# A change to a kernel

A Trainium2 kernel in raw Bass. Each change is traced through the code before it is run; then its result is given, and at the end why.

## The inputs

From the reference program:

~~~python
kernel_name = 'mk_conv_seq_d1_conv_nhwc512_08b3f2'
_drawn_inputs = setup_inputs
def setup_inputs(seed: int = 0):
    np.random.seed(seed)
    _w = jnp.asarray
    def _rec_inputs():
        import jax
        import jax.numpy as jnp
        _gk = jax.random.key(seed)
        x = 7.22e-05 + 1 * jax.random.normal(jax.random.fold_in(_gk, 1), (16, 32, 32, 512), jnp.float32)
        return x
    x = _rec_inputs()
    def _L0_conv_setup():
        import jax, jax.numpy as jnp
        import numpy as np
        CH = 512
        HEADS = 8
        HEAD_CH = 64
        HIDDEN = HEADS * HEAD_CH
        GROUPS = 32
        EPS = 1e-05
        def group_norm(x, scale, offset):
            b, h, w, c = x.shape
            xg = x.reshape(b, h, w, GROUPS, c // GROUPS)
            mean = jnp.mean(xg, axis=(1, 2, 4), keepdims=True)
            var = jnp.var(xg, axis=(1, 2, 4), keepdims=True)
            xg = (xg - mean) * jax.lax.rsqrt(var + EPS)
            return xg.reshape(b, h, w, c) * scale + offset
        key = jax.random.key(seed)
        ks = jax.random.split(key, 6)
        x = jax.random.normal(ks[0], (16, 32, 32, CH), dtype=jnp.float32)
        gn_scale = jnp.ones((CH,), dtype=jnp.float32)
        gn_offset = jnp.zeros((CH,), dtype=jnp.float32)
        w_qkv = jax.random.normal(ks[1], (CH, 3 * HIDDEN), dtype=jnp.float32) * 0.02
        w_out = jax.random.normal(ks[2], (HIDDEN, CH), dtype=jnp.float32) * 0.02
        b_out = jax.random.normal(ks[3], (CH,), dtype=jnp.float32) * 0.02
        return {'x': x, 'gn_scale': gn_scale, 'gn_offset': gn_offset, 'w_qkv': w_qkv, 'w_out': w_out, 'b_out': b_out}
    _L0_conv_all = _L0_conv_setup()
    _L0_conv_in = {k: v for k, v in _L0_conv_all.items() if k in ('gn_scale', 'gn_offset', 'w_qkv', 'w_out', 'b_out', )}
    del _L0_conv_all
    return {
        "x": x,
        "L0_conv_gn_scale": _L0_conv_in["gn_scale"],
        "L0_conv_gn_offset": _L0_conv_in["gn_offset"],
        "L0_conv_w_qkv": _L0_conv_in["w_qkv"],
        "L0_conv_w_out": _L0_conv_in["w_out"],
        "L0_conv_b_out": _L0_conv_in["b_out"],
    }
def setup_inputs(seed=0):
    import zlib
    import numpy as np
    out = dict(_drawn_inputs(seed))
    spreads = {'L0_conv_gn_scale': (1.0, 0.6), 'L0_conv_gn_offset': (0.0, 0.742)}
    factors = {'L0_conv_b_out': 3.014}
    for name, (base, spread) in spreads.items():
        noise = np.random.default_rng([zlib.crc32(name.encode()), seed]).standard_normal(out[name].shape)
        drawn = base * np.exp(spread * noise) if base else spread * noise
        out[name] = jnp.asarray(drawn.astype(out[name].dtype))
    for name, factor in factors.items():
        out[name] = (out[name] * factor).astype(out[name].dtype)
    return out
~~~

## The kernel

This version passes the check below. Parts that the changes do not touch are left out, as marked.

~~~python
import numpy as np
import concourse.bass as bass
from concourse import mybir
from contextlib import ExitStack
F32, F16, I32 = mybir.dt.float32, mybir.dt.float16, mybir.dt.int32
ACT = mybir.ActivationFunctionType
ALU = mybir.AluOpType
AX = mybir.AxisListType
P = 128
B, TOK, CH = 16, 1024, 512
HEADS, HD = 8, 64
GROUP = 16
EPS = 1e-5
CC = CH // P
TB = TOK // P
HALF = 512
VW = 130
LO = HD + 1
PV_COLS = 3 * (LO + HD) + LO
UNITS = 64
TOP = 2.0 ** 14
ROWC = 2.0 ** 15
PLACED, PLACED_LOW = 2 * 16, 16
SHIFT_UP = 8 * float(np.log(2.0))
EXPONENT = 0x7F800000
RSQRT_GUESS = float(0x5F3759DF)
NEWTON = 3
PIECES = 2 * CC
NORMED_MAX = float(GROUP * TOK) ** 0.5
Q_SCALE, K_SCALE, V_SCALE = 3, 4, 5
Q_HI, Q_LO, K_HI, K_LO = range(4)
DVE_STEPS = 3
COEF_STEPS = 5
TOP_LEAD = 8
def head_slot(pair, hh):
    return (pair % 2) * 2 + hh
def rows_of(hh):
    return slice(hh * HD, hh * HD + HD)
def v_slot(head):
    return head + 4 if head < 4 else head - 4
def unit_max(step, u, last=False):
    head, qb = divmod(16 * step + u + TOP_LEAD, TB)
    return [] if last and head == HEADS else [("max", head // 2 % 4, head % 2, qb)]
def unit_shift(step, u, last=False):
    return [2 * head_of(step, u) + qb // 4 for _, pair, hh, qb in unit_max(step, u, last) if qb % 4 == 3]
def head_of(step, u):
    return (16 * step + u + TOP_LEAD) // TB
def unit_stats(step, u, last=False):
    kind = {(0, 15): "mean", (1, 3): "var"}.get((step, u))
    return [(kind,)] if kind and not last else []
def stats_before(step, u, last=False):
    return unit_stats(step, u - 1, last) if u > 0 else unit_stats(step - 1, 15, last) if step > 0 else []
JOBS = [["qk"] * 3 + ["out"] * 4 + ["qk"], ["qk"] * 3 + ["out"] * 4 + ["qk"],
        ["qk"] * 3 + ["v"] * 4 + ["qk"], ["qk"] * 3 + ["v"] * 4 + ["qk"]]
def unit_job(step, u, first=False, last=False):
    j = u // 2
    kind = JOBS[step][j]
    if kind == "qk":
        ahead, n = divmod(j + 1, 8)
        use = ("qk", (step + 1 + ahead) % 4, "qk"[n % 2], n // 2)
        return [] if last and next_image(use, step) else [use]
    if kind == "out":
        return [] if first else [("out", j - 3 + 4 * step)]
    return [] if last else [("v", j - 3 + 4 * (step - 2))]
def next_image(use, step):
    return use[0] == "v" or (use[0] == "qk" and step >= 2 and use[1] < 2)
def job_before(step, u, first=False, last=False):
    return unit_job(step, u - 1, first, last) if u % 2 == 0 and u > 0 else []
def unit_part(step, u, last=False):
    return [("part", u % TB, u // TB)] if last and step == 3 else []
TURNS = {(0, 1): ("xt", 0), (0, 3): ("xt", 1), (0, 4): ("ot", 3), (0, 5): ("xt", 2), (0, 8): ("xt", 3),
         (2, 0): ("ot", 0), (2, 8): ("ot", 1), (3, 4): ("ot", 2)}
def unit_turn(step, u, first=False, last=False):
    use = TURNS.get((step, u))
    if use is None or (last and use[0] == "xt") or (first and step == 0 and use[0] == "ot"):
        return []
    return [use]
def turn_late(step, u):
    return (step, u) == (0, 5)
def maxima_first(u):
    return u % 4 == 2
def ring_of(first=False, last=False):
    ring = []
    for v in range(UNITS):
        ring += [("score", v)] + unit_turn(v // 16, v % 16, first, last)
    return ring
BN_AT = {(0, 5): (0, 2), (0, 7): (4, 6), (0, 11): (1, 3), (0, 13): (5, 7)}
AGGREGATE_AT, NEWTON_AT = (0, 14), (1, 5)
Z_AT = [(1, 8), (1, 10), (1, 13), (1, 15), (2, 2), (2, 5), (2, 7), (2, 10)]
TANH_AT = [(1, 9), (1, 11), (1, 14), (2, 0), (2, 3), (2, 6), (2, 8), (2, 11)]
SILU_FROM = (1, 10)
BIAS_AT = {(3, 0): 0, (3, 2): 1, (3, 5): 2, (3, 6): 3}
LATE_BIAS_AT = {(1, 0): 4, (1, 2): 5, (1, 6): 6, (1, 8): 7}
def silu_ops(step, u):
    n = 16 * step + u - 16 * SILU_FROM[0] - SILU_FROM[1]
    first = 3 * (n // 2) + 2 * (n % 2)
    return [divmod(k, 4) for k in range(first, first + 2 - n % 2) if 0 <= k < 4 * PIECES]
def image_of_tops(b, step, u):
    return b + (16 * step + u + TOP_LEAD) // (8 * HEADS)
def image_of(use, b, step):
    if use[0] == "xt" or next_image(use, step):
        return b + 1
    if use[0] == "out" or (use[0] == "ot" and step == 0):
        return b - 1
    return b
JOBS_PROLOGUE = [("qk", 0, "qk"[i % 2], i // 2) for i in range(4)] + [("v", t) for t in range(TB)] + [("qk", 1, "q", 0)]
PROLOGUE = ([("mean",), ("var",)] + JOBS_PROLOGUE[:4]
            + [use for t in range(TB) for use in [("v", t)] + ([("max", 0, 0, t - 2)] if t >= 2 else [])]
            + [JOBS_PROLOGUE[-1], ("max", 0, 0, 6), ("max", 0, 0, 7)])
TOPS = ("max", "mean", "var")
IMAGE_JOBS = [x for s in range(4) for u in range(0, 16, 2) for x in unit_job(s, u)]
HI_PARTS = ("qk", "v")
class Count:
    PER_IMAGE = {"side": len(IMAGE_JOBS), "hi": sum(x[0] in HI_PARTS for x in IMAGE_JOBS),
                 "top": HEADS * TB + 2}
    def __init__(self, side=0, hi=0, top=0, ring=0, mark=None):
        self.side, self.hi, self.top, self.ring = side, hi, top, ring
        self.mark = dict(mark or {"qk": 0, "v": 0})
    def passed(self, use):
        if use[0] in TOPS:
            self.top = self.top + 1
            return
        self.side = self.side + 1
        self.hi = self.hi + (use[0] in HI_PARTS)
        if use[0] in self.mark:
            self.mark[use[0]] = self.side
    def next_slot(self):
        slot = self.ring % 2
        self.ring = self.ring + 1
        return slot
    def later(self, images):
        n = {name: images * per for name, per in self.PER_IMAGE.items()}
        return Count(self.side + n["side"], self.hi + n["hi"], self.top + n["top"], self.ring,
                     {kind: at + n["side"] for kind, at in self.mark.items()})
assert len(ring_of()) % 2 == 0 and B % 2 == 0
def wait(eng, sem, count):
    if not isinstance(count, int) or count > 0:
        eng.wait_ge(sem, count)
def conv_attention(nc, x, gamma, beta, w_qkv, w_out, b_out, out):
    x_blocks = x.rearrange("b h w c -> (b h w) c").rearrange("(n p) c -> n p c", p=P)
    out_blocks = out.rearrange("b h w c -> (b h w) c").rearrange("(n p) c -> n p c", p=P)
    ctx = ExitStack()
    with ctx:
        def sb(name, shape, dt):
            return ctx.enter_context(nc.sbuf_tensor(name, shape, dt))
        def ps(name, shape, dt):
            return ctx.enter_context(nc.psum_tensor(name, shape, dt))
        def sem(name):
            return ctx.enter_context(nc.semaphore(name))
        ident32 = sb("ident32", [P, P], F32)
        group_mean = sb("group_mean", [P, P], F32)
        gam = sb("gam", [P, CC], F32)
        bet = sb("bet", [P, CC], F32)
        bias = sb("bias", [P, CH], F32)
        wq = sb("wq", [P, 2, CC, 3 * CH], F16)
        wo = sb("wo", [P, 2, CC, CH], F16)
        red = sb("red", [P, 8], F32)
        red_w = sb("red_w", [P, CC], F32)
        top = sb("top", [P, 8], F32)
        pw = sb("pw", [P, 8], F32)
        sc = sb("sc", [P, 8], F32)
        inv = sb("inv", [P, 8], F32)
        tot = sb("tot", [P, 8], F32)
        cns = sb("cns", [P, 4], F32)
        absg = sb("absg", [P, CC], F32)
        absb = sb("absb", [P, CC], F32)
        bound = sb("bound", [P, CC], F32)
        bound16 = sb("bound16", [P, CC], F16)
        X = sb("X", [P, 2, CC, TOK], F32)
        xn = X[:, :, :, :].rearrange("p a c n -> p (a c n)").bitcast(F16).rearrange(
            "p (a c h j n) -> p a c h j n", a=2, c=CC, h=2, j=2)
        x_in = sb("x_in", [P, 2, CH], F32)
        z = sb("z", [P, 2, HALF], F32)
        th = sb("th", [P, 2, HALF], F32)
        st = sb("st", [P, CC, 12], F32)
        mv = sb("mv", [P, CC, 2], F32)
        gn = sb("gn", [P, 17, CC], F32)
        gmean, dev, dev2, vd, veps, half_v, three_halves, half_bits, root, a_c, ma_c, b_c, ah, bh, az, bz, one_half = (
            gn[:, i, :] for i in range(17))
        nt = sb("nt", [P, 2, CC], F32)
        QK = sb("QK", [P, 4, TOK], F16)
        QK1 = sb("QK1", [P, 4, 2, TOK], F16)
        QK2 = sb("QK2", [P, 4, 2, TOK], F16)
        V = sb("V", [P, TB, 12, VW], F16)
        mx = sb("mx", [P, 2, TB], F32)
        ms = sb("ms", [P, 2, TB], F16)
        P32 = sb("P32", [P, 2, 2 * HALF], F32)
        Ph = sb("Ph", [P, 4, 2 * HALF], F16)
        Pl = sb("Pl", [P, 4, 2 * HALF], F16)
        pv_sum = sb("pv_sum", [P, 2, 4, HD], F32)
        den = sb("den", [P, 2, 4], F32)
        O32 = sb("O32", [P, 2, TB, P], F32)
        OT = sb("OT", [P, 2, CC, TOK], F16)
        res = sb("res", [P, 4, CH], F32)
        res_end = X[:, 0, :, :].rearrange("p c n -> p (c n)").rearrange("p (t n) -> p t n", t=TB)
        w_stage = V[:, :, :, :].rearrange("p t h c -> p (t h c)")[:, 0:2 * CC * 3 * CH].bitcast(F32).rearrange(
            "p (c n) -> p c n", c=CC)
        wo_stage = P32[:, :, :].rearrange("p a b -> p (a b)").rearrange("p (c n) -> p c n", c=CC)
        w_abs = X[:, 1, :, :].rearrange("p c n -> p (c n)").bitcast(F16)[:, 0:CC * 3 * CH].rearrange(
            "p (c n) -> p c n", c=CC)
        x_first = [x_in[:], z[:], th[:], Ph[:, 0:2, :].rearrange("p a n -> p (a n)").bitcast(F32).rearrange(
            "p (t c) -> p t c", t=2)]
        rows = nc.dram_tensor("shift_rows", (2, HALF), F16, kind="Internal").ap()
        ST = ps("ST", [P, 2, 2 * HALF], F32)
        PV = ps("PV", [P, 512], F32)
        SD = ps("SD", [P, 512], F32)
        TP = ps("TP", [P, 2 * HALF], F32)
        bound_psum = ST[:, :, :].rearrange("p a (b n) -> p (a b) n", n=512)
        w_loaded = [sem(f"w_loaded{c}") for c in range(CC)]
        wo_loaded = sem("wo_loaded")
        gn_loaded = sem("gn_loaded")
        bias_loaded = sem("bias_loaded")
        w_scaled = sem("w_scaled")
        wq_lo_ready = sem("wq_lo_ready")
        wo_ready = sem("wo_ready")
        v_free = sem("v_free")
        const_ready = sem("const_ready")
        maxima_in = sem("maxima_in")
        maxima_out = sem("maxima_out")
        setup_step = sem("setup_step")
        w_abs_ready = sem("w_abs_ready")
        bound_out = sem("bound_out")
        setup_done = sem("setup_done")
        x_loaded = [sem(f"x_loaded{i}") for i in range(TB // 2)]
        xt_filled = sem("xt_filled")
        xt_out = sem("xt_out")
        ot_filled = sem("ot_filled")
        ot_hi = sem("ot_hi")
        ot_lo = sem("ot_lo")
        res_loaded = [sem(f"res_loaded{i}") for i in range(4)]
        res_end_loaded = [sem(f"res_end_loaded{half}") for half in range(2)]
        res_biased = sem("res_biased")
        stored = [sem(f"stored{i}") for i in range(4)]
        side_filled = sem("side_filled")
        placed = [sem(f"placed{i}") for i in range(2)]
        placed_low = [sem(f"placed_low{i}") for i in range(2)]
        side_hi = sem("side_hi")
        side_drained = sem("side_drained")
        top_filled = sem("top_filled")
        top_drained = sem("top_drained")
        bn_done = sem("bn_done")
        chan_stats = sem("chan_stats")
        dve_step = sem("dve_step")
        dev_ready = sem("dev_ready")
        guess_ready = sem("guess_ready")
        newton_step = sem("newton_step")
        coef_step = sem("coef_step")
        coef_ready = sem("coef_ready")
        silu_ready = sem("silu_ready")
        xn_f32 = sem("xn_f32")
        silu_step = sem("silu_step")
        xn_hi = sem("xn_hi")
        xn_lo = sem("xn_lo")
        v_moved = sem("v_moved")
        shift_ready = sem("shift_ready")
        shift_row = [sem(f"shift_row{half}") for half in range(2)]
        shift_placed = [sem(f"shift_placed{half}") for half in range(2)]
        scores_ready = sem("scores_ready")
        exp_done = sem("exp_done")
        lo_dve = sem("lo_dve")
        lo_pool = sem("lo_pool")
        pv_done = sem("pv_done")
        pv_out = sem("pv_out")
        o_normed = sem("o_normed")
        def wait_placed(eng, pairs):
            for hh in range(2):
                wait(eng, placed[hh], PLACED * pairs)
                wait(eng, placed_low[hh], PLACED_LOW * pairs)
        def prologue_bank(cnt):
            return PV[:] if cnt.side % 2 else SD[:]
        def end_bank(t):
            return (TP[:, 0:HALF], TP[:, HALF:], SD[:])[t % 3]
        block = ctx.enter_context(nc.Block())
        @block.sync
        def _(sp):
            for i in range(TB // 2):
                src = x_blocks[2 * i:2 * i + 2].rearrange("o p c -> p o c")
                sp.dma_start(x_first[i], src).then_inc(x_loaded[i], 16)
                if i == 0:
                    for dst, values in ((gam, gamma), (bet, beta)):
                        sp.dma_start(dst[:], values.rearrange("(c p) -> p c", p=P), allow_slow_non_contiguous=True
                                     ).then_inc(gn_loaded, 16)
            for c in range(CC):
                sp.dma_start(w_stage[:, c], w_qkv[bass.ts(c, P)]).then_inc(w_loaded[c], 16)
            sp.dma_start(wo_stage, w_out.rearrange("(c p) n -> p c n", p=P)).then_inc(wo_loaded, 16)
            sp.dma_start(bias[:], b_out.rearrange("(o c) -> o c", o=1).to_broadcast([P, CH])
                         ).then_inc(bias_loaded, 16)
            def load_x(image, i):
                src = x_blocks[bass.ds(sp.snap(image * TB + 2 * i), 2)].rearrange("o p c -> p o c")
                wait(sp, xt_filled, 4 * image + i)
                sp.dma_start(x_in[:], src).then_inc(x_loaded[i], 16)
            def load_res(image, t):
                src = x_blocks[bass.ds(sp.snap(image * TB + t), 1)].rearrange("o p c -> p (o c)")
                wait(sp, stored[t % 4], 32 * image + 16 * (t // 4))
                sp.dma_start(res[:, t % 4, :], src).then_inc(res_loaded[t % 4], 16)
            def load_end(half):
                blocks = slice((B - 1) * TB + 4 * half, (B - 1) * TB + 4 * half + 4)
                sp.dma_start(res_end[:, 4 * half:4 * half + 4], x_blocks[blocks].rearrange("o p c -> p o c")
                             ).then_inc(res_end_loaded[half], 16)
            def store_end(t, drained):
                dst = out_blocks[(B - 1) * TB + t:(B - 1) * TB + t + 1].rearrange("o p c -> p (o c)")
                sp.wait_ge(side_drained, drained)
                sp.dma_start(dst, res_end[:, t]).then_inc(stored[t % 4], 16)
            def store(image, t, drained):
                dst = out_blocks[bass.ds(sp.snap(image * TB + t), 1)].rearrange("o p c -> p (o c)")
                wait(sp, side_drained, drained)
                sp.dma_start(dst, res[:, t % 4, :]).then_inc(stored[t % 4], 16)
            def place(pair, cnt):
                sp.wait_ge(side_drained, cnt.mark["qk"])
                for hh in range(2):
                    r, other, slot = rows_of(hh), rows_of(1 - hh), head_slot(pair, hh)
                    for dst, src in ((QK1[r, slot], QK[r, Q_HI:4:K_HI - Q_HI]),
                                     (QK1[other, slot], QK[r, Q_HI:4:K_LO - Q_HI])):
                        sp.dma_start(dst, src).then_inc(placed[hh], 16)
                for hh in range(2):
                    r, slot = rows_of(hh), head_slot(pair, hh)
                    sp.dma_start(QK2[r, slot], QK[r, Q_LO:K_HI + 1]).then_inc(placed_low[hh], 16)
            def place_shift(b, n):
                head, half = n // 2 % HEADS, n % 2
                pair, hh = head // 2, head % 2
                sp.wait_ge(shift_ready, 2 * HEADS * b + n + 1)
                sp.dma_start(rows[half].rearrange("(p j) -> p j", j=4), ms[:, hh, 4 * half:4 * half + 4]
                             ).then_inc(shift_row[half], 16)
                sp.wait_ge(shift_row[half], 16 * HEADS * b + 16 * (n // 2) + 16)
                sp.dma_start(QK2[rows_of(1 - hh), head_slot(pair, hh), 0, bass.ts(half, HALF)],
                             rows[half:half + 1].to_broadcast([HD, HALF])).then_inc(shift_placed[half], 16)
            def move_v(b):
                sp.wait_ge(pv_done, UNITS * b + 1)
                sp.dma_start(V[:, :, 0:4, :], V[:, :, 8:12, :]).then_inc(v_moved, 16)
            def step(b, s, cnt, first=False, last=False):
                for u in range(16):
                    for use in unit_part(s, u, last):
                        cnt.passed(use)
                    if u % 2 == 0:
                        for use in unit_job(s, u, first, last):
                            cnt.passed(use)
                    if s == 0 and not last:
                        if u == 0 and first:
                            load_x(b + 1, 0)
                        if u in (1, 3, 5):
                            load_x(b + 1, (1, 3, 5).index(u) + 1)
                    if s == 0 and u == 12:
                        move_v(b)
                    if s == 1 and u == 0 and not first:
                        load_res(b - 1, 7)
                    if s == 2 and u == 4:
                        for t in range(0 if last else 4):
                            load_res(b, t)
                    if last and s in (1, 2) and u == 2:
                        load_end(s - 1)
                    if u == 5 and not (last and s == 3):
                        place((s + 1) % 4, cnt)
                    if s == 3 and u == 14 and not isinstance(b, int):
                        load_x(b + 2, 0)
                    for n in unit_shift(s, u, last):
# ... lines 356 to 392 left out
        def _(pool):
# ... lines 394 to 437 left out
            def low_xn(image, par, i):
                c, half = i % CC, i // CC
                pool.wait_ge(xn_hi, PIECES * image + i + 1)
                nc.gpsimd.tensor_tensor(xn[:, par, c, half, 1], z[:, i % 2], xn[:, par, c, half, 0],
                                        ALU.subtract).then_inc(xn_lo, 1)
            def silu(image, par, i, op):
                c, half = i % CC, i // CC
                n = 3 * PIECES * (image - 1) + 3 * i
                if op == 0:
                    pool.wait_ge(silu_ready, PIECES * image + i + 1)
                    nc.gpsimd.tensor_tensor(th[:, i % 2], z[:, i % 2], th[:, i % 2], ALU.mult).then_inc(silu_step, 1)
                if op == 1:
# ... lines 450 to 459 left out
            def add_bias(image, t):
                pool.wait_ge(res_loaded[t % 4], 32 * image + 16 * (t // 4) + 16)
                nc.gpsimd.tensor_tensor(res[:, t % 4, :], res[:, t % 4, :], bias[:], ALU.add
                                        ).then_inc(res_biased, 1)
            def add_bias_end(t):
                pool.wait_ge(res_end_loaded[t // 4], 16)
                nc.gpsimd.tensor_tensor(res_end[:, t], res_end[:, t], bias[:], ALU.add).then_inc(res_biased, 1)
            def low_probs(b, v):
                pool.wait_ge(exp_done, UNITS * b + v + 1)
                wait(pool, pv_done, UNITS * b + v - 3)
                nc.gpsimd.tensor_tensor(Pl[:, v % 4, HALF:], P32[:, v % 2, HALF:], Ph[:, v % 4, HALF:], ALU.subtract
                                        ).then_inc(lo_pool, 1)
            def normalise(b, half):
                pool.wait_ge(pv_out, 16 * b + half + 1)
                pair, hh, q = half // 4 % 4, half // 2 % 2, half % 2
                if hh == q == 0:
                    wait(pool, ot_filled, 4 * b + half // 4 - 1)
                nc.gpsimd.tensor_tensor(O32[:, pair % 2, 4 * q:4 * q + 4, rows_of(hh)],
                                        pv_sum[:, half % 2],
                                        den[:, half % 2, :].unsqueeze(2).to_broadcast([P, 4, HD]), ALU.mult
                                        ).then_inc(o_normed, 1)
            def step(b, s, par, first=False, last=False):
                for u in range(16):
                    v = 16 * s + u
                    if not (first and v == 0):
                        low_probs(b, v - 1)
                    if v % 4 == 3 and not (first and v == 3):
                        normalise(b, v // 4 - 1)
                    if (s, u) == NEWTON_AT and not last:
                        newton(b + 1)
                        coefficients(b + 1)
                    for i, op in [] if last else silu_ops(s, u):
                        silu(b + 1, 1 - par, i, op)
                    if (s, u) in BIAS_AT and not last:
                        add_bias(b, BIAS_AT[s, u])
                    if last and s == 2 and u >= TB:
                        add_bias_end(u - TB)
                    if (s, u) in LATE_BIAS_AT and not first:
                        add_bias(b - 1, LATE_BIAS_AT[s, u])
            newton(0)
            coefficients(0)
            for i in range(PIECES):
                low_xn(0, 0, i)
            pool.wait_ge(bias_loaded, 16)
# ... lines 504 to 522 left out
        def _(act):
# ... lines 524 to 538 left out
            def turned(use, image, par, cnt):
                slot = cnt.next_slot()
                if use[0] == "xt":
                    act.wait_ge(xt_filled, 4 * image + use[1] + 1)
                    nc.scalar.activation(X[:, par, :, bass.ts(use[1], 2 * P)],
                                         ST[:, slot].rearrange("p (c n) -> p c n", c=CC), ACT.Copy
                                         ).then_inc(xt_out, 1)
                else:
                    act.wait_ge(ot_filled, 4 * image + use[1] + 1)
                    nc.scalar.activation(OT[:, 0, use[1], :], ST[:, slot], ACT.Copy).then_inc(ot_hi, 1)
            def silu_z(image, par, i):
                c, tokens = i % CC, bass.ts(i // CC, HALF)
                act.wait_ge(coef_ready, image + 1)
                wait(act, xn_lo, PIECES * image + i - 1)
                nc.scalar.activation(z[:, i % 2], X[:, par, c, tokens], ACT.Identity, scale=az[:, c:c + 1],
                                     bias=bz[:, c:c + 1])
            def silu_tanh(image, par, i):
                c, tokens = i % CC, bass.ts(i // CC, HALF)
                wait(act, xn_lo, PIECES * image + i - 1)
                nc.scalar.activation(th[:, i % 2], X[:, par, c, tokens], ACT.Tanh, scale=ah[:, c:c + 1],
                                     bias=bh[:, c:c + 1]).then_inc(silu_ready, 1)
            def exponentials(b, v, cnt):
                slot = cnt.next_slot()
                act.wait_ge(scores_ready, UNITS * b + v + 1)
                wait(act, lo_dve, UNITS * b + v - 1)
                wait(act, lo_pool, UNITS * b + v - 1)
                nc.scalar.activation(P32[:, v % 2, :], ST[:, slot, :], ACT.Exp, scale=cns[:, 0:1])
                wait(act, pv_done, UNITS * b + v - 3)
                nc.scalar.activation(Ph[:, v % 4, :], ST[:, slot, :], ACT.Exp, scale=cns[:, 0:1]
                                     ).then_inc(exp_done, 1)
            def step(b, s, par, cnt, first=False, last=False):
                for u in range(16):
# ... lines 571 to 574 left out
                    for use in unit_turn(s, u, first, last):
                        turned(use, image_of(use, b, s), 1 - par, cnt)
                    if (s, u) in TANH_AT and not last:
                        silu_tanh(b + 1, 1 - par, TANH_AT.index((s, u)))
                    if (s, u) in Z_AT and not last:
                        silu_z(b + 1, 1 - par, Z_AT.index((s, u)))
                for use in unit_job(s, 15, first, last):
                    side(use, image_of(use, b, s), cnt)
# ... lines 583 to 586 left out
            nc.scalar.activation(w_abs, w_stage, ACT.Abs, scale=sc[:, 0:1]).then_inc(w_abs_ready, 1)
            for n, use in enumerate([None] * PIECES + JOBS_PROLOGUE):
                if use is None:
                    silu_z(0, 0, n)
                    silu_tanh(0, 0, n)
                    if n < PIECES - 3:
                        continue
                    use = JOBS_PROLOGUE[n - PIECES + 3]
                elif n < PIECES + 3:
                    continue
                if use == JOBS_PROLOGUE[0]:
# ... lines 598 to 620 left out
        def _(dve):
            steps = [0]
            def then(ins):
                steps[0] += 1
                ins.then_inc(setup_step, 1)
                dve.wait_ge(setup_step, steps[0])
            def scale_of(dst, inverse, size):
                n = size.shape[1]
                then(nc.vector.tensor_scalar(size, size, 1e-30, None, ALU.max))
                then(nc.vector.tensor_scalar(pw[:, 0:n].bitcast(I32), size.bitcast(I32), EXPONENT, None,
                                             ALU.bitwise_and))
                then(nc.vector.tensor_scalar(inverse, pw[:, 0:n], 1.0 / TOP, None, ALU.mult))
                then(nc.vector.reciprocal(dst, inverse))
            def side(use, image, cnt, bank=SD[:]):
                kind = use[0]
                dve.wait_ge(side_filled, cnt.side + 1)
                if kind in HI_PARTS:
                    dve.wait_ge(side_hi, cnt.hi + 1)
                if kind == "qk":
                    _, pair, which, half = use
                    cols = bass.ts(half, HALF)
                    wait_placed(dve, 4 * image + pair)
                    hi, lo, col = (Q_HI, Q_LO, Q_SCALE) if which == "q" else (K_HI, K_LO, K_SCALE)
                    nc.vector.scalar_tensor_tensor(out=QK[:, lo, cols], in0=bank, scalar=sc[:, col:col + 1],
                                                   in1=QK[:, hi, cols], op0=ALU.mult,
                                                   op1=ALU.subtract).then_inc(side_drained, 1)
                if kind == "v":
                    wait(dve, v_moved, 16 * image)
                    nc.vector.scalar_tensor_tensor(
                        out=V[:, use[1], 4:12, LO:LO + HD], in0=bank.rearrange("p (h d) -> p h d", d=HD),
                        scalar=sc[:, V_SCALE:V_SCALE + 1], in1=V[:, use[1], 4:12, 1:LO],
                        op0=ALU.mult, op1=ALU.subtract).then_inc(side_drained, 1)
                if kind == "out":
                    dve.wait_ge(res_biased, TB * image + use[1] + 1)
                    nc.vector.scalar_tensor_tensor(out=res[:, use[1] % 4, :], in0=SD[:],
# ... lines 656 to 658 left out
            def part(use, cnt, bank=SD[:]):
                _, t, n = use
                dve.wait_ge(side_filled, cnt.side + 1)
                if n == 0:
                    dve.wait_ge(res_biased, TB * (B - 1) + t + 1)
                else:
                    dve.wait_ge(side_drained, cnt.side + 1 - TB)
                nc.vector.scalar_tensor_tensor(out=res_end[:, t], in0=bank, scalar=cns[:, 1:2], in1=res_end[:, t],
                                               op0=ALU.mult, op1=ALU.add).then_inc(side_drained, 1)
                cnt.passed(use)
            def low_output(pair, image, slot):
                dve.wait_ge(ot_filled, 4 * image + pair + 1)
                dve.wait_ge(ot_hi, 4 * image + pair + 1)
                nc.vector.tensor_tensor(OT[:, 1, pair, :], ST[:, slot], OT[:, 0, pair, :], ALU.subtract
                                        ).then_inc(ot_lo, 1)
            def shifts(hh, half, cnt):
                blocks = slice(4 * half, 4 * half + 4)
                dve.wait_ge(top_drained, cnt.top)
                nc.vector.tensor_scalar(ms[:, hh, blocks], mx[:, hh, blocks], cns[:, 3:4], -1.0 / (HD * ROWC),
                                        ALU.subtract, ALU.mult).then_inc(shift_ready, 1)
            def top_use(use, image, cnt):
                dve.wait_ge(top_filled, cnt.top + 1)
                if use[0] == "mean":
                    n = DVE_STEPS * image
                    nc.vector.tensor_copy(gmean, TP[:, 0:CC]).then_inc(top_drained, 1)
# ... lines 684 to 688 left out
                    nc.vector.tensor_tensor(vd, dev2, mv[:, :, 1], ALU.add).then_inc(dev_ready, 1)
                elif use[0] == "var":
                    n = DVE_STEPS * image + 2
                    nc.vector.tensor_scalar(veps, TP[:, 0:CC], EPS, None, ALU.add
# ... lines 693 to 706 left out
            def channel_stats(image, par, i):
                c, half = i // 2, i % 2
                dve.wait_ge(xt_out, 4 * image + 2 * half + 2)
                stats = nc.vector.bn_stats(st[:, c, 6 * half:6 * half + 6], X[:, par, c, bass.ts(half, HALF)])
                if i == 7:
                    stats.then_inc(bn_done, 1)
            def aggregate(image):
                for c in range(CC):
                    aggr = nc.vector.bn_aggr(mv[:, c, :], st[:, c, :])
                aggr.then_inc(chan_stats, 1)
                dve.wait_ge(chan_stats, image + 1)
            def silu(image, par, i):
                c, half = i % CC, i // CC
                dve.wait_ge(silu_ready, PIECES * image + i + 1)
                nc.vector.scalar_tensor_tensor(out=z[:, i % 2], in0=th[:, i % 2], scalar=1.0, in1=z[:, i % 2],
                                               op0=ALU.add, op1=ALU.mult).then_inc(xn_f32, 1)
                dve.wait_ge(xn_f32, PIECES * image + i + 1)
                nc.vector.tensor_copy(xn[:, par, c, half, 0], z[:, i % 2]).then_inc(xn_hi, 1)
            def low_probs(b, v):
                dve.wait_ge(exp_done, UNITS * b + v + 1)
                wait(dve, pv_done, UNITS * b + v - 3)
                nc.vector.tensor_tensor(Pl[:, v % 4, 0:HALF], P32[:, v % 2, 0:HALF], Ph[:, v % 4, 0:HALF],
                                        ALU.subtract).then_inc(lo_dve, 1)
            def sums(b, half):
                dve.wait_ge(pv_done, UNITS * b + 4 * half + 4)
                wait(dve, o_normed, 16 * b + half - 1)
                both = PV[:, 0:3 * (LO + HD)].rearrange("p (q c) -> p q c", q=3)[:, :, 1:]
                nc.vector.reciprocal(den[:, half % 2, :], PV[:, 0:PV_COLS:LO + HD])
                nc.vector.tensor_copy(pv_sum[:, half % 2, 3, :], PV[:, 3 * (LO + HD) + 1:PV_COLS])
                nc.vector.tensor_reduce(pv_sum[:, half % 2, 0:3, :], both.rearrange("p q (j d) -> p q d j", j=2), AX.X,
                                        ALU.add).then_inc(pv_out, 1)
            def step(b, s, par, cnt, first=False, last=False):
                turned = []
                for u in range(16):
                    v = 16 * s + u
                    if (s, u) == AGGREGATE_AT and not last:
                        dve.wait_ge(bn_done, b + 2)
                    for use in stats_before(s, u, last):
                        top_use(use, b + 1, cnt)
                    if v % 4 == 2 and not (first and v == 2):
                        sums(b, v // 4 - 1)
                    for use in job_before(s, u, first, last):
# ... lines 749 to 751 left out
                    for use, slot in turned:
                        low_output(use[1], image_of(use, b, s), slot)
                    if not (first and v == 0):
                        low_probs(b, v - 1)
                    for use in unit_max(s, u, last):
# ... lines 757 to 759 left out
                    turned = [(use, slot) for use, slot in turned if use[0] == "ot"]
                    if not last:
                        if (s, u) in BN_AT:
                            for i in BN_AT[s, u]:
                                channel_stats(b + 1, 1 - par, i)
                        if (s, u) == AGGREGATE_AT:
                            aggregate(b + 1)
                for use in unit_part(s, 15, last):
# ... lines 768 to 782 left out
            def w_maximum(c):
                dve.wait_ge(w_loaded[c], 16)
                then(nc.vector.tensor_reduce(red_w[:, c:c + 1], w_stage[:, c], AX.X, ALU.max,
                                             apply_absolute_value=True))
            def w_low(section):
                cols = bass.ts(section, CH)
                nc.vector.scalar_tensor_tensor(out=wq[:, 1, :, cols], in0=w_stage[:, :, cols], scalar=sc[:, 0:1],
                                               in1=wq[:, 0, :, cols], op0=ALU.mult, op1=ALU.subtract
                                               ).then_inc(wq_lo_ready, 1)
# ... lines 792 to 805 left out
            w_maximum(2)
            top_use(("mean",), 0, cnt)
            w_maximum(3)
            top_use(("var",), 0, cnt)
            then(nc.vector.tensor_reduce(red[:, 0:1], red_w[:], AX.X, ALU.max))
            dve.wait_ge(wo_loaded, 16)
# ... lines 812 to 878 left out
        def _(pe):
            PASSES = [(c, i, j) for c in range(CC) for i, j in ((0, 0), (0, 1), (1, 0))]
            def three_passes(bank, stationary, moving, part):
                for c, i, j in PASSES if part is None else PASSES[:6] if part == 0 else PASSES[6:]:
                    ins = nc.tensor.matmul(bank, stationary(i, c), moving(j, c),
                                           start=(c == 0 and i + j == 0), stop=(c == CC - 1 and i == 1))
                return ins
            def top_use(use, image, cnt):
                wait(pe, top_drained, cnt.top)
                if use[0] == "max":
# ... lines 889 to 892 left out
                    for kh in range(2):
                        ins = nc.tensor.matmul(TP[:, bass.ts(kh, HALF)],
                                               QK1[:, slot, 0, qb // 4 * HALF + qb % 4:(qb // 4 + 1) * HALF:4],
                                               QK1[:, slot, 1, bass.ts(kh, HALF)], start=True, stop=True)
                if use[0] == "mean":
                    pe.wait_ge(chan_stats, image + 1)
                    ins = nc.tensor.matmul(TP[:, 0:CC], group_mean[:], mv[:, :, 0], start=True, stop=True)
                if use[0] == "var":
                    pe.wait_ge(dev_ready, image + 1)
                    ins = nc.tensor.matmul(TP[:, 0:CC], group_mean[:], vd, start=True, stop=True)
                ins.then_inc(top_filled, 1)
                cnt.passed(use)
            def side(use, image, par, cnt, part=None, bank=SD[:], banks=1):
                kind = use[0]
                if part != 1:
                    wait(pe, side_drained, cnt.side + 1 - banks)
                if kind in ("qk", "v") and part != 1:
                    half = use[3] if kind == "qk" else use[1] // 4
                    pe.wait_ge(xn_lo, PIECES * image + CC * (half + 1))
                if kind == "qk":
                    _, pair, which, half = use
                    col = pair * P + (0 if which == "q" else CH)
                    ins = three_passes(bank, lambda i, c: wq[:, i, c, col:col + P],
                                       lambda j, c: xn[:, par, c, half, j], part)
                if kind == "v":
                    half, block = divmod(use[1], TB // 2)
                    ins = three_passes(bank, lambda i, c: xn[:, par, c, half, i, bass.ts(block, P)],
                                       lambda j, c: wq[:, j, c, 2 * CH:3 * CH], part)
                if kind == "out":
                    if part != 1:
                        pe.wait_ge(ot_lo, 4 * image + 4)
# ... lines 924 to 929 left out
            def part(use, cnt, bank=SD[:], banks=1):
                _, t, n = use
                pairs = ((0, 1), (2,), (3,))[n]
                pe.wait_ge(side_drained, cnt.side + 1 - banks)
                pe.wait_ge(ot_lo, 4 * (B - 1) + pairs[-1] + 1)
                for c in pairs:
                    for i, j in ((0, 0), (0, 1), (1, 0)):
                        ins = nc.tensor.matmul(bank, OT[:, i, c, bass.ts(t, P)], wo[:, j, c, :],
                                               start=(c == pairs[0] and i + j == 0), stop=(c == pairs[-1] and i == 1))
                ins.then_inc(side_filled, 1)
                cnt.passed(use)
# ... lines 941 to 953 left out
            def wait_ring(entry, b, first, last):
                ring = ring_of(first, last)
                at = ring.index(entry)
                if at < 2:
                    wait(pe, exp_done, UNITS * b - 1 + at)
                    return
                kind, n = ring[at - 2]
                if kind == "score":
                    pe.wait_ge(exp_done, UNITS * b + n + 1)
                elif kind == "xt":
                    pe.wait_ge(xt_out, 4 * (b + 1) + n + 1)
                else:
# ... lines 966 to 1005 left out
            def turns(b, s, u, cnt, first, last):
                for use in unit_turn(s, u, first, last):
                    wait_ring(use, b, first, last)
                    turn(use, image_of(use, b, s), cnt.next_slot(), x_in)
            def step(b, s, par, cnt, first=False, last=False):
                for u in range(16):
# ... lines 1012 to 1014 left out
                    scores(b, v, cnt.next_slot())
                    if not turn_late(s, u):
                        turns(b, s, u, cnt, first, last)
                    if u % 2 == 0:
                        if maxima_first(u):
                            for use in unit_max(s, u, last):
                                top_use(use, image_of_tops(b, s, u), cnt)
                        if not (first and v < 2):
                            times_v(*before, cnt)
                        if not maxima_first(u):
                            for use in unit_max(s, u, last):
                                top_use(use, image_of_tops(b, s, u), cnt)
# ... lines 1027 to 1030 left out
                    else:
# ... lines 1032 to 1037 left out
                        for use in unit_part(s, u, last):
                            part(use, cnt)
                        if not (first and v < 2):
                            times_v(*before, cnt)
                        for use in unit_stats(s, u, last):
                            top_use(use, b + 1, cnt)
            def par_of(use, s, par):
                return 1 - par if next_image(use, s) else par
            cnt = Count()
            pe.wait_ge(const_ready, 5)
            for i in range(TB // 2):
                wait(pe, xt_out, i - 1)
                turn(("xt", i), 0, cnt.next_slot(), x_first[i])
            top_use(("mean",), 0, cnt)
            top_use(("var",), 0, cnt)
            pe.wait_ge(w_abs_ready, 1)
            pe.wait_ge(xt_out, TB // 2)
# ... lines 1055 to 1091 left out
_INS = ["x", "L0_conv_gn_scale", "L0_conv_gn_offset", "L0_conv_w_qkv", "L0_conv_w_out", "L0_conv_b_out"]
def kernel(**inputs):
    import concourse.bacc as bacc
    from concourse.bass_utils import run_bass_kernel_spmd as run
    nc = bacc.Bacc("TRN2", target_bir_lowering=False, num_devices=1)
    arrays, args = {}, []
    for name in _INS:
        a = np.ascontiguousarray(inputs[name])
        arrays[f"in_{name}"] = a
        args.append(nc.dram_tensor(f"in_{name}", a.shape, mybir.dt.from_np(a.dtype), kind="ExternalInput").ap())
    args.append(nc.dram_tensor("out_0", (B, 32, 32, CH), F32, kind="ExternalOutput").ap())
    conv_attention(nc, *args)
    return run(nc, [arrays], core_ids=[0]).results[0]["out_0"]
~~~

## The check

Each version is built for the chip and then run in the instruction-level simulator with its race detector on. The run must end, and the outputs must be finite and agree with the reference within bounds. A version can fail by a data race, a semaphore race, a deadlock, NaN or inf, wrong values, a read of memory that it has not written, or a refusal by the build. The simulator fills memory that was never written with NaN and refuses most reads of bytes that still belong to an earlier tile. The race detector takes semaphore waits and drains, with what follows from them, as order. Queue order serves between TensorE's matmuls and transposes, except in the row-tile case below; on another engine it does not order a compute instruction's write after an earlier compute instruction's read, whatever the distance. It also counts as data races, when nothing orders them, two engines on one PSUM bank and 32-partition quadrant, reads included; two matmuls from different row tiles of one tiling mode into one bank and quadrant; and two Pool instructions in which different Q7 cores both read or both write the same 16 partitions, the cores being counted from each operand's start partition. A wait on an engine's compute instruction covers its earlier compute instructions. Most reads of SBUF or PSUM bytes last written under another tensor's name are refused, padding included.

## Change 1, to the kernel above

~~~diff
--- before.py
+++ after.py
@@ -46,7 +46,7 @@
 def head_of(step, u):
     return (16 * step + u + TOP_LEAD) // TB
 def unit_stats(step, u, last=False):
-    kind = {(0, 15): "mean", (1, 3): "var"}.get((step, u))
+    kind = {(0, 13): "mean", (0, 15): "var"}.get((step, u))
     return [(kind,)] if kind and not last else []
 def stats_before(step, u, last=False):
     return unit_stats(step, u - 1, last) if u > 0 else unit_stats(step - 1, 15, last) if step > 0 else []
@@ -84,17 +84,18 @@
     for v in range(UNITS):
         ring += [("score", v)] + unit_turn(v // 16, v % 16, first, last)
     return ring
-BN_AT = {(0, 5): (0, 2), (0, 7): (4, 6), (0, 11): (1, 3), (0, 13): (5, 7)}
-AGGREGATE_AT, NEWTON_AT = (0, 14), (1, 5)
-Z_AT = [(1, 8), (1, 10), (1, 13), (1, 15), (2, 2), (2, 5), (2, 7), (2, 10)]
-TANH_AT = [(1, 9), (1, 11), (1, 14), (2, 0), (2, 3), (2, 6), (2, 8), (2, 11)]
-SILU_FROM = (1, 10)
+BN_AT = {(0, 4): (0,), (0, 5): (2,), (0, 6): (4,), (0, 7): (6,), (0, 9): (1, 3), (0, 10): (5, 7)}
+AGGREGATE_AT, NEWTON_AT = (0, 11), (1, 0)
+Z_AT = [(1, 2), (1, 6), (1, 9), (1, 12), (1, 15), (2, 3), (2, 6), (2, 9)]
+TANH_AT = [(1, 3), (1, 7), (1, 10), (1, 13), (2, 0), (2, 4), (2, 7), (2, 10)]
+SILU_FROM, SILU_UNITS = (1, 4), 26
 BIAS_AT = {(3, 0): 0, (3, 2): 1, (3, 5): 2, (3, 6): 3}
 LATE_BIAS_AT = {(1, 0): 4, (1, 2): 5, (1, 6): 6, (1, 8): 7}
 def silu_ops(step, u):
     n = 16 * step + u - 16 * SILU_FROM[0] - SILU_FROM[1]
-    first = 3 * (n // 2) + 2 * (n % 2)
-    return [divmod(k, 4) for k in range(first, first + 2 - n % 2) if 0 <= k < 4 * PIECES]
+    if not 0 <= n < SILU_UNITS:
+        return []
+    return [divmod(k, 4) for k in range(4 * PIECES * n // SILU_UNITS, 4 * PIECES * (n + 1) // SILU_UNITS)]
 def image_of_tops(b, step, u):
     return b + (16 * step + u + TOP_LEAD) // (8 * HEADS)
 def image_of(use, b, step):
~~~

### Trace

1. Hunks in order.
 - `unit_stats`: "mean" moves from (0,15) to (0,13), "var" from (1,3) to (0,15). Touches `TP[:, 0:CC]`, `top_filled`, `top_drained`, `chan_stats`, `dev_ready`, and through `stats_before` the DVE order.
 - `BN_AT`, `AGGREGATE_AT`: bn_stats now at (0,4),(0,5),(0,6),(0,7),(0,9),(0,10); aggregation at (0,11). Touches `X`, `st`, `mv`, `xt_out`, `bn_done`.
 - `NEWTON_AT`: (1,5) becomes (1,0); Pool order, `gn`, `nt`.
 - `Z_AT`, `TANH_AT`: ACT writes of `z`, `th`; `coef_ready`, `xn_lo`, `silu_ready`.
 - `SILU_FROM`, `SILU_UNITS`, `silu_ops`: Pool's 32 silu operations over 26 units.

2. Order of tops on PE and DVE. PE runs `unit_stats` at odd u after `times_v`, and `unit_max` at even u. `unit_max(s,u)` as printed returns a use for every u, though, so how odd u's maxima are issued on PE lies in lines 1032 to 1037, left out. On DVE, `stats_before(s,u)` gives the stats of u-1 at the start of unit u, before `unit_max(s,u)`. So PE order is max 13, mean, max 14, max 15, var if the unseen odd maxima precede the stats; DVE order is max 13, mean (at u=14), max 14, max 15, var (at u=16, that is (1,0)). `stats_before(1,0)` takes `unit_stats(0,15)`, since step > 0. Old (0,15) used this same path for mean, so the boundary case is served. Both sides keep one order, and `cnt.top` counts two stats per image: `PER_IMAGE` top = 64+2 still holds.

3. Does mean's input exist? PE's mean does `pe.wait_ge(chan_stats, image + 1)`; PE issues it at (0,13). DVE's aggregate is at (0,11), at the end of unit 11. Before it DVE needs `bn_done`, which `stats.then_inc(bn_done, 1)` gives only `if i == 7`.
 The wait sits under `(s, u) == AGGREGATE_AT`, `dve.wait_ge(bn_done, b + 2)`: image 0 gives 1, image b+1 gives b+2. Is i=7 last issued? The order is 0,2,4,6,1,3,5,7: at (0,10) 5 then 7, so yes. A wait on 7 covers earlier bn_stats on that engine. Closed.

4. bn_stats source. `dve.wait_ge(xt_out, 4 * image + 2 * half + 2)`, half = i % 2. i in {0,2,4,6} needs xt 0 and 1; {1,3,5,7} needs all four. TURNS puts xt at (0,1),(0,3),(0,5),(0,8); ACT turns them in the ring at those units. DVE at unit 4 waits for xt 1: PE issues it at unit 3 after scores, ACT evacuates it in unit 3. ACT's path to xt 1 passes the exponential of unit 3 (`lo_dve >= UNITS*b+v-1`, that is low_probs through v-2=1, done by DVE in unit 2). DVE's unit 4 runs low_probs(3) before bn. No cycle. For half 1 at unit 9: xt 3 comes at unit 8; ACT's exponential of 8 or 9 needs low_probs 6 or 7, done by DVE in units 7 and 8. This closes too, with `lo_dve` behind.

5. Does PE's xt turn wait on something late? `wait_ring` for ("xt",3) at unit 8 looks two ring entries back, namely score 7 for `at-2` (ring ... score 7, score 8, xt 3), requiring exp_done of 7. Score 9 looks back to score 8, score 10 to xt... each is ACT work before DVE unit 10. `ring_of` uses TURNS, unaltered. Fine.

6. PE at (0,13) blocking on `chan_stats`. PE is then held until DVE ends unit 11. DVE unit 11 needs: low_probs(10), with exp 10 and `pv_done >= v-3`=7; maxima of unit 11; bn_done. PE by (0,13) has issued score 13 and times_v for earlier units (before runs about v-2 = 11). DVE's max 11 was issued by PE before. `sums` at v%4==2 needs pv_done through 4*half+4: at v=10, half=1, pv_done 8. Met. No cycle.

7. PE at (0,15) blocking on `dev_ready`. DVE sets it in mean's drain, at unit 14 start. There DVE has `sums(b,2)` after stats (v=14, v%4==2): pv_done 12; stats come first. Mean is filled by PE at 13. DVE's unit 13 work: low_probs(12), exp 12, fine. After mean, dev2 and vd wait on `dve_step` (lines 684 to 688 left out, unaltered). `mv[:, :, 1]` is read on DVE after aggregate's `dve.wait_ge(chan_stats, ...)`. Good. Var's fill then waits `top_drained` at its count: max 15 must be drained by DVE at unit 15, which holds nothing later than PE's unit 15. Does PE put max 15 before var? If the unseen lines put it in the odd branch before, it drains in DVE's unit 15; DVE then needs low_probs(14) with exp 14 (`lo_pool` through 12). No dependence on PE beyond unit 15. Old mean at the same spot waited equally.

8. Pool: newton at (1,0). Pool unit (1,0): low_probs(15), then newton(b+1), waiting on DVE's var drain (`guess_ready`, presumably; lines left out). DVE drains var at start of (1,0). Does DVE need Pool to get there? DVE unit 15's waits include exp 14 and `pv_done`; o_normed comes only at sums. DVE at (1,0) begins with stats, before low_probs(15). Pool's low_probs(15) needs exp_done 16 of step 0's v=15, which needs lo_pool through v-2=13. PE's var at unit 15 follows `times_v` of about v=13, needing lo_pool 13's part, which Pool issued in unit 14. Closed: Pool has passed that before newton.
 During newton, Pool's normalise(3) at v=19 and LATE_BIAS (1,0) come after newton; add_bias of block 4 then feeds DVE "out" at `res_biased`. JOBS[1] out is at j=3..6, u=6..12; that is throughput only. In (1,0) the late bias add needs `res_loaded`, which SP supplies from `stored` without newton.

9. gn overwrites. Coefficients for b+1 overwrite `az,bz,ah,bh`, read by ACT for image b's silu. Last image-b ACT reading was in the previous block's (2,10) TANH. Ordering: silu_ready → Pool's/DVE's xn chain → Pool low parts complete in program before newton(b+1); Pool's op 0 does `pool.wait_ge(silu_ready, ...)` for i=7, which covers earlier ACT work. Closed. DVE's early writes to gmean (1 unit earlier now) against Pool's old newton reads: the previous coefficients finished before `coef_ready`, a half image ago; DVE knows through an existing chain of `lo_pool`→exp_done. Closed.

10. Does new `silu_ops` cover 0..31 once? 32n//26 telescopes: n=0 gives 0..0, n=1: 1..1 (64//26=2), n=25: 30..31 (800//26=30, 32). Start v=20, end v=45 = (2,13). At n=4, 128//26=4, 160//26=6: ops 4,5. So piece i starts at n with 4i in range: i=1 n=4→wait, 4i <32(n+1)/26: 4 at n=3? 128//26=4 is the exclusive end, so n=4. Units: i=0: n=0 (v=20); i=1: n=4 (24)... 8: n=6 (192//26=7, 224//26=8 exclusive; n=6 ends at 8, so n=7): v=26 or 27. 11. Correction to the end of step 10, with f(n) = 32n//26: 0,1,2,3,4,6,7,8,9,11,12,13,14,16,17,18,19,20,22,23,24,25,27,28,29,30,32. Piece starts (op 0) fall at v = 20, 24, 27, 30, 33, 37, 40, 43; piece ends (op 3) at v = 23, 26, 29, 32, 36, 39, 42, 45. All 32 ops occur once, in order, so the `silu_step` counts built from n = 3·PIECES·(image−1)+3i stay valid.

12. Does Pool and ACT pacing form a cycle? TANH units are 19, 23, 26, 29, 32, 36, 39, 42: each one unit before its Pool op 0, which waits `silu_ready`. Z units are 18, 22, 25, 28, 31, 35, 38, 41; piece i waits `xn_lo` through piece i−2. Z 2 at 25 needs Pool's v=23; Z 3 at 28 needs 26; Z 4 at 31 needs 29; Z 5 at 35 needs 32; Z 6 at 38 needs 36; Z 7 at 41 needs 39. Pool's unit w needs exponentials only through w−1, always earlier on ACT. No cycle, wherever in the unit the exponential sits.

13. Reuse of `z`, `th` and `X`. `silu_z` and `silu_tanh` both wait `xn_lo >= PIECES*image + i - 1`, which counts the low part of piece i−2, the last reader of slot i%2; timing does not enter. Pool's writes to `xn` cover X of the same (c, half), whose ACT readers are covered by `silu_ready` i+1. bn_stats readers precede `chan_stats`, mean, var, newton. Lines 450 to 459 are left out but not altered.

14. PE consumers of xn. The first next-image v job is at (2,6), v=38, needing `xn_lo` 4: piece 3 ends at v=32. Pair 0's half 1 needs 8 pieces, near v=48; piece 7 ends at 45. Late readiness would only wait.

15. `st`, `mv` reuse. DVE rewrites `st` after `dve.wait_ge(chan_stats, image + 1)` of the previous image, which completes bn_aggr. `mv` is rewritten after PE's previous mean, covered by DVE's `top_filled` wait. The last image skips stats, BN, newton and silu under `not last`, on every engine alike.

16. Weighing. The riskiest places are PE blocking on `dev_ready` at (0,15), only two units after mean, and Pool blocking in newton at (1,0). The first closes because `top_use` of mean is the opening work of DVE's unit 14, before `sums`; the second because DVE's unit (1,0) opens with var. Buffer hazards rest on count waits that the change leaves intact, chiefly `wait(act, xn_lo, PIECES * image + i - 1)`. The remaining doubt lies in the left-out lines of `step`, `newton` and `coefficients`. The forecast is that the version passes.

Verdict before the run: it passes the check (chance of passing: 88 in 100).

### Result

The version passed the check. It also gave the right result on a Trainium2 chip.

## Why change 1 passed

A near version deadlocked:

~~~text
DeadlockException: Deadlock detected!
simulate(): machine quiescent with 6 timeline(s) still parked — deadlock:
  Core 0: DVE waits for an instruction of its own.
  The program has branches, so an instruction said to be still to come may never run.
  Core 0: DVE is stuck at I-5909 (EventSemaphore, just before kernel.py:735): bn_done (Sem147) is 1 and must be >= 2. DVE I-5921 (BNStats, kernel.py:711) would add 1, but comes 8 instructions after this wait, on the same engine; 2 more instructions would add to it.
[cut]
~~~

From that version to this one:

~~~diff
--- before.py
+++ after.py
@@ -47,5 +47,5 @@
     return (16 * step + u + TOP_LEAD) // TB
 def unit_stats(step, u, last=False):
-    kind = {(0, 11): "mean", (0, 15): "var"}.get((step, u))
+    kind = {(0, 13): "mean", (0, 15): "var"}.get((step, u))
     return [(kind,)] if kind and not last else []
 def stats_before(step, u, last=False):
@@ -86,8 +86,8 @@
     return ring
 BN_AT = {(0, 4): (0,), (0, 5): (2,), (0, 6): (4,), (0, 7): (6,), (0, 9): (1, 3), (0, 10): (5, 7)}
-AGGREGATE_AT, NEWTON_AT = (0, 10), (1, 0)
-Z_AT = [(1, 1), (1, 4), (1, 7), (1, 11), (1, 14), (2, 2), (2, 5), (2, 9)]
-TANH_AT = [(1, 2), (1, 5), (1, 8), (1, 12), (1, 15), (2, 3), (2, 6), (2, 10)]
-SILU_FROM, SILU_UNITS = (1, 2), 28
+AGGREGATE_AT, NEWTON_AT = (0, 11), (1, 0)
+Z_AT = [(1, 2), (1, 6), (1, 9), (1, 12), (1, 15), (2, 3), (2, 6), (2, 9)]
+TANH_AT = [(1, 3), (1, 7), (1, 10), (1, 13), (2, 0), (2, 4), (2, 7), (2, 10)]
+SILU_FROM, SILU_UNITS = (1, 4), 26
 BIAS_AT = {(3, 0): 0, (3, 2): 1, (3, 5): 2, (3, 6): 3}
 LATE_BIAS_AT = {(1, 0): 4, (1, 2): 5, (1, 6): 6, (1, 8): 7}
~~~

The tightest place is DVE's wait for its own last bn_stats. In `step`, `if (s, u) == AGGREGATE_AT and not last: dve.wait_ge(bn_done, b + 2)` stands at the top of the unit, while `channel_stats` runs near its end. Only `if i == 7: stats.then_inc(bn_done, 1)` raises `bn_done`, and `BN_AT` puts i = 7 last, at (0, 10). With `AGGREGATE_AT` = (0, 11), the wait comes after that instruction in DVE's program, so it can be met.

The near version had the same `BN_AT` but `AGGREGATE_AT` = (0, 10). The wait then stood ahead of its own increment in one unit. The message says exactly this: `bn_done` is 1 and must be >= 2 (b = 0), and BNStats I-5921, which would add 1, comes after wait I-5909 on the same engine. The rule comes from the code's order and the message: an engine cannot pass a wait whose increment lies later in its own stream.

The kernel before the change was protected the same way: i = 7 at (0, 13), aggregation at (0, 14). Pieces of silu at new units rest on count waits such as `wait(act, xn_lo, PIECES * image + i - 1)`, which timing does not alter.

The trace in hindsight. Step 3 decided it: it puts i = 7 at (0,10) and aggregation at (0,11), though it does not say that the wait opens unit 11. Step 16 ranks other places as riskiest.

Step 9 is false twice. "1 unit earlier now": DVE took mean at (1,0) and now takes it at (0,14), two units earlier. "a half image ago": from newton at v = 16 to the next gmean write at v = 14 is 62 units of 64.

Steps 2, 6, 7, 8, 9 and 12 lean on left-out lines for odd-unit maxima, `times_v`, newton, coefficients and silu's last operations. The pass settles the doubts about blocking at (0,15) and (1,0) for this run.

To carry over. When a unit table that schedules a producer and a wait on the same engine is moved, check where inside the unit each one is issued: a wait at the unit's top needs its increment in an earlier unit.
